# A change to a kernel

A Trainium2 kernel in raw Bass. Each change is traced through the code before it is run; then its result is given, and at the end why.

## The inputs

From the reference program:

~~~python
kernel_name = 'mk_seq_postln_d1_jaxref_r8_af33ec'
_drawn_inputs = setup_inputs
def setup_inputs(seed: int=0):
    np.random.seed(seed)
    _w = jnp.asarray
    def _L0_attn_setup():
        import jax, jax.numpy as jnp
        import numpy as np
        B, S, D = (4, 512, 128)
        key = jax.random.key(seed)
        ks = jax.random.split(key, 7)
        scale = 1.0 / np.sqrt(D)
        return {'x': jax.random.normal(ks[0], (B, S, D), dtype=jnp.float32), 'W_in': jax.random.normal(ks[1], (D, D), dtype=jnp.float32) * scale, 'W_select': jax.random.normal(ks[2], (D, D), dtype=jnp.float32) * scale, 'W_gate': jax.random.normal(ks[3], (D, D), dtype=jnp.float32) * scale, 'W_out': jax.random.normal(ks[4], (D, D), dtype=jnp.float32) * scale, 'W_delta': jax.random.normal(ks[5], (D, D), dtype=jnp.float32) * scale, 'log_a': jax.random.normal(ks[6], (D,), dtype=jnp.float32) * 0.1}
    _L0_attn_in = _L0_attn_setup()
    def _L0_ffn_setup():
        import jax, jax.numpy as jnp
        import numpy as np
        TOPK = 8
        BN_EPS = 1e-05
        key = jax.random.key(seed)
        ks = jax.random.split(key, 5)
        b, n, d = (2, 128, 128)
        h, nk, kd = (8, 32, 128)
        ne = nk * nk
        scale = 0.02
        return {'inputs': jax.random.normal(ks[0], (b, n, d), jnp.float32), 'gamma': jnp.ones((d,), jnp.float32), 'beta': jnp.zeros((d,), jnp.float32), 'w_q': jax.random.normal(ks[1], (2 * h * kd, d), jnp.float32) * scale, 'keys': jax.random.normal(ks[2], (h, nk, 2, kd), jnp.float32) * scale, 'key_in': jax.random.normal(ks[3], (ne, d), jnp.float32) * scale, 'key_out': jax.random.normal(ks[4], (ne, d), jnp.float32) * scale}
    _L0_ffn_in = _L0_ffn_setup()
    _d = {'L0_attn_x': _L0_attn_in['x'], 'L0_attn_W_in': _L0_attn_in['W_in'], 'L0_attn_W_select': _L0_attn_in['W_select'], 'L0_attn_W_gate': _L0_attn_in['W_gate'], 'L0_attn_W_out': _L0_attn_in['W_out'], 'L0_attn_W_delta': _L0_attn_in['W_delta'], 'L0_attn_log_a': _L0_attn_in['log_a'], 'L0_ffn_gamma': _L0_ffn_in['gamma'], 'L0_ffn_beta': _L0_ffn_in['beta'], 'L0_ffn_w_q': _L0_ffn_in['w_q'], 'L0_ffn_keys': _L0_ffn_in['keys'], 'L0_ffn_key_in': _L0_ffn_in['key_in'], 'L0_ffn_key_out': _L0_ffn_in['key_out']}
    _x0 = _d['L0_attn_x']
    _d['L0_attn_x'] = jax.random.normal(jax.random.fold_in(jax.random.key(seed), 1), (4, 1024, 128), dtype=_x0.dtype)
    del _x0
    return _d
def setup_inputs(seed=0):
    import zlib
    import numpy as np
    out = dict(_drawn_inputs(seed))
    spreads = {'L0_ffn_gamma': (1.0, 0.6), 'L0_ffn_beta': (0.0, 0.8)}
    factors = {'L0_attn_log_a': 7.388,
     'L0_ffn_w_q': 8.0,
     'L0_ffn_keys': 8.0,
     'L0_ffn_key_in': 8.0,
     'L0_ffn_key_out': 8.0}
    for name, (base, spread) in spreads.items():
        noise = np.random.default_rng([zlib.crc32(name.encode()), seed]).standard_normal(out[name].shape)
        drawn = base * np.exp(spread * noise) if base else spread * noise
        out[name] = jnp.asarray(drawn.astype(out[name].dtype))
    for name, factor in factors.items():
        out[name] = (out[name] * factor).astype(out[name].dtype)
    return out
~~~

## The kernel

This version passes the check below. Parts that the changes do not touch are left out, as marked.

~~~python
from contextlib import ExitStack
import concourse.bass as bass
from concourse import mybir
ALU = mybir.AluOpType
ACT = mybir.ActivationFunctionType
AX_X = mybir.AxisListType.X
F32 = mybir.dt.float32
F16 = mybir.dt.float16
U16 = mybir.dt.uint16
U32 = mybir.dt.uint32
I32 = mybir.dt.int32
P = 128
# ... lines 13 to 17 left out
def seqffn_kernel(nc, x, w_in, w_select, w_gate, w_out, w_delta, log_a, gamma, beta, w_q, keys,
                  key_in, key_out, out):
    B, S, D = x.shape
    H, NK, _, KD = keys.shape
    NE = NK * NK
    TOPK = 8
    T = B * S // P
    CH = 4
    CW = CH * P
    NCH = T // CH
    GR = 4
    NG = NCH // GR
    ROW_CH = S // CW
    ROWS = 2 * H
    NCAND = 20
    SL = H * TOPK
    JL, JH = 4, NK // 4
    assert D == P and KD == P and NK == 32 and H == 8 and NE == JH * P and GR % ROW_CH == 0
    x_v = x.rearrange("b (n p) d -> p (b n) d", p=P)
    out_v = out.rearrange("b (n p) d -> p (b n) d", p=P)
    with ExitStack() as ctx:
        def sb(name, shape, dt=F32):
            return ctx.enter_context(nc.sbuf_tensor(name, shape, dt))
        def sem(name):
            return ctx.enter_context(nc.semaphore(name))
        psum = ctx.enter_context(nc.psum_tensor("psum", [P, 8 * 512], F32))
        def bank(i):
            return psum[:, i * 512:(i + 1) * 512]
# ... lines 46 to 53 left out
        nat = sb("nat", [P, 17, P])
        trn = sb("trn", [P, 17, P])
        wq = sb("wq", [P, ROWS, P])
        ko = sb("ko", [P, JH, P])
        msim = sb("msim", [P, ROWS * NK])
        xs = sb("xs", [P, GR, CH, P])
        arena = sb("arena", [P, 27648])
        xT, absd, ex1, lnd, relu, sp, decay, tin, sel, gate, states, outg = (
            arena[:, i * GR * CW:(i + 1) * GR * CW].rearrange("p (k w) -> p k w", k=GR) for i in range(12))
        st1 = sb("st1", [P, T, 6])
        mv1 = sb("mv1", [P, T, 2])
        rstd1 = sb("rstd1", [P, T])
        x1 = sb("x1", [P, T, P])
        x1T = sb("x1T", [P, (T + 4) * P])
        bst = sb("bst", [P, NCH, 6])
# ... lines 69 to 71 left out
        RH = 2 * H
        xn = sb("xn", [P, 2, P])
        sims = sb("sims", [P, 2, ROWS, NK])
        vals = sb("vals", [P, 2, RH, TOPK])
        idx = sb("idx", [P, 2, RH, TOPK], U32)
        ixf = sb("ixf", [P, RH, TOPK])
        iyf = sb("iyf", [P, RH, TOPK])
        cand = sb("cand", [P, RH, NCAND])
        code = sb("code", [P, RH, NCAND])
        top = sb("top", [P, RH, TOPK])
        dif = sb("dif", [P, RH, NCAND])
        ex = sb("ex", [P, RH * NCAND])
        marked = sb("marked", [P, RH, NCAND])
        words = sb("words", [P, 2, RH, NCAND])
        picked = sb("picked", [P, 2, RH, TOPK])
        exk = sb("exk", [P, RH, TOPK])
        zsum = sb("zsum", [P, RH])
        zinv = sb("zinv", [P, RH])
        wk = sb("wk", [P, RH, TOPK])
        codes = sb("codes", [P, 2, 2 * SL], U16)
        lists = sb("lists", [P, 4, 2 * SL], F16)
# ... lines 93 to 95 left out
        gl = arena[:, 4096:8192].rearrange("p (j w) -> p j w", j=JH)
        pt = arena[:, 8192:12288].rearrange("p (j w) -> p j w", j=JH)
        hots = arena[:, 12288:12288 + 7 * HW].bitcast(F16)
        hoty = hots[:, 0:2 * HW].rearrange("p (t k s) -> p t k s", k=NK, s=2)
        hotx = hots[:, 2 * HW:6 * HW].rearrange("p (b t k s) -> p b t k s", b=2, k=NK, s=2)
        hotw = hots[:, 6 * HW:14 * HW].rearrange("p (b w t k s) -> p b w t k s", b=2, w=2, k=NK, s=2)
        zf = nat[:, 0:CH, :]
# ... lines 103 to 108 stand in the diff
        picked16 = picked[:, :, :, :].rearrange("p w h k -> p w (h k)").bitcast(U16).rearrange(
            "p w (k s) -> p w k s", s=2)
# ... lines 111 to 118 stand in the diff
        b_lists = bank(7)[:, 0:256].bitcast(F16)
        names = """passed iota_done ld_w ld_wout ld_keys ld_rest ld_x ld_x0 ld_x1 ld_x2 ld_x3 c_ident c_iota c_misc
            w_trn w_evac m_mm m_evac c_cols c_nega
            xT_mm xT_evac z_delta z_in z_sel z_gate abs_done relu_done e_done ln_done sp_raw sp_done decay_done
            tin_done sel_done gate_done upd_done scan_done gated y1_mm x1_sum st1_done mv1_done sd1 rstd1_done
            nrm x1T_mm x1T_evac bst_done x1_copy bmv_done bsd_done bsd_inv bsc_half bsc_mu bsc_done
# ... lines 125 to 131 stand in the diff
        block = ctx.enter_context(nc.Block())
        def wait(eng, name, value):
            if isinstance(value, int) and value <= 0:
                return
            eng.wait_ge(s[name], value)
        def hold(eng, name, value):
            wait(eng, name, value)
            if not isinstance(value, int):
                eng.sem_inc(s["passed"], 1)
        @block.sync
        def _(sp_eng):
            def group(g):
                for k in range(GR):
                    wait(sp_eng, "xT_mm", g * GR + (k + 1 - GR))
                    sp_eng.dma_start(xs[:, k, :, :], x_v[:, bass.ds(g * (GR * CH) + k * CH, CH), :]).then_inc(
                        s[f"ld_x{k}"], 16)
                    if k == 0 and isinstance(g, int):
                        for n, w in enumerate((w_delta, w_in, w_select, w_gate)):
                            sp_eng.dma_start(nat[:, n, :], w).then_inc(s["ld_w"], 16)
            group(0)
            for k in range(B):
                n = T // B
                sp_eng.dma_start(x1[:, k * n:(k + 1) * n, :], x_v[:, k * n:(k + 1) * n, :]).then_inc(s["ld_x"], 16)
            with sp_eng.Fori(1, NG) as g:
                group(g)
            for g in range(2):
                sp_eng.dma_start(nat[:, 5 + 2 * g:7 + 2 * g, :],
                                 keys[4 * g:4 * g + 4].rearrange("h k p d -> (h k) p d")).then_inc(s["ld_keys"], 16)
            for jl in range(JL):
                for dst, src in ((nat[32 * jl:32 * jl + 32, 9:17, :], key_in), (ko[32 * jl:32 * jl + 32, :, :], key_out)):
                    sp_eng.dma_start(dst, src.rearrange("(i l h) d -> l i h d", l=JL, h=JH)[jl]).then_inc(s["ld_keys"], 16)
            sp_eng.dma_start(wq[:, :, :], w_q.rearrange("(r k) d -> k r d", k=P)).then_inc(s["ld_keys"], 16)
            def relayout(q):
                hold(sp_eng, "p_evac", q * 4 + 4)
                wait(sp_eng, "a_done", q * JH)
                for c in range(4):
                    for jl in range(JL):
                        sp_eng.dma_start(pt[32 * jl:32 * jl + 32, :, c * P:(c + 1) * P],
                                         pev[32 * c:32 * c + 32, jl * JH:(jl + 1) * JH, :]).then_inc(s["relaid"], 16)
            def store(q):
                wait(sp_eng, "out_done", q + 1)
                sp_eng.dma_start(out_v[:, bass.ds(q * CH, CH), :], outb[:, :, :]).then_inc(s["stored"], 16)
            relayout(0)
            with sp_eng.Fori(1, NCH) as q:
                relayout(q)
                store(q - 1)
            store(NCH - 1)
            sp_eng.wait_ge(s["stored"], 16 * NCH)
        @block.gpsimd
        def _(pool):
# ... lines 182 to 184 left out
            pool.memset(x1T[:, T * P:(T + 4) * P], 0.0).then_inc(s["c_misc"], 1)
# ... lines 186 to 191 left out
            def update(g, k):
# ... lines 193 to 195 left out
                pool.tensor_tensor(tin[:, k], tin[:, k], sel[:, k], ALU.mult).then_inc(s["upd_done"], 1)
            def gate_out(g, k):
# ... lines 198 to 201 left out
                pool.tensor_tensor(outg[:, k], states[:, k], gate[:, k], ALU.mult).then_inc(s["gated"], 1)
            for k in range(GR):
                update(0, k)
            with pool.Fori(1, NG) as g:
# ... lines 206 to 210 left out
            def x1_back(g):
                for k in range(GR):
                    wait(pool, "nrm", g * GR + (k + 1))
                    pool.tensor_copy(x1[:, bass.ds(g * (GR * CH) + k * CH, CH), :], xs[:, k, :, :]).then_inc(s["x1_copy"], 1)
            x1_back(0)
            with pool.Fori(1, NG) as g:
                x1_back(g)
            def low_part(m, par, hf):
                g = slice(32 * hf, 32 * hf + 32)
                wait(pool, "hoty_done", m * 2 + (hf + 1))
                if hf == 0:
                    wait(pool, "p_mm", m - 1)
                w_lo = listsT[:, 3, 64 * hf:64 * hf + 64].rearrange("p (g s) -> p g s", s=2)
# ... lines 224 to 229 stand in the diff
                pool.tensor_scalar(ixf[:, :, :], idx[:, 0], float(CODE_BASE), float(NK), ALU.add, ALU.mult).then_inc(
                    s["ixf_done"], 1)
                wait(pool, "ixf_done", m + 1)
                wait(pool, "hi_done", m)
                iy = iyf[:, :, :]
                pool.tensor_tensor(code[:, :, 0:8], ixf[:, :, 0:1].to_broadcast([P, RH, 8]), iy, ALU.add)
                pool.tensor_tensor(code[:, :, 8:12], ixf[:, :, 1:2].to_broadcast([P, RH, 4]), iy[:, :, 0:4], ALU.add)
                pool.tensor_tensor(code[:, :, 12:16].rearrange("p h (a b) -> p h a b", a=2),
                                   ixf[:, :, 2:4].unsqueeze(3).to_broadcast([P, RH, 2, 2]),
# ... lines 239 to 267 stand in the diff
            act.dma_start(cols[:, 1:2], gamma.rearrange("(d o) -> d o", o=1)).then_inc(s["ld_rest"], 16)
            act.dma_start(cols[:, 2:3], beta.rearrange("(d o) -> d o", o=1)).then_inc(s["ld_rest"], 16)
            act.dma_start(nat[:, 4, :], w_out).then_inc(s["ld_wout"], 16)
            def weights_out(g):
                lo, hi = W_GROUPS[g]
                act.wait_ge(s["w_trn"], g + 1)
                act.activation(trn[:, lo:hi, :], b_w[g][:, 0:(hi - lo) * P], ACT.Copy).then_inc(s["w_evac"], 1)
# ... lines 275 to 281 stand in the diff
                for k in range(GR):
                    c = g * GR + k
                    wait(act, "z_delta", c + 1)
                    wait(act, "e_done", g)
                    act.activation(absd[:, k], b_delta[k % 2], ACT.Abs).then_inc(s["abs_done"], 1)
                    wait(act, "z_in", c + 1)
                    wait(act, "scan_done", c + 1 - GR)
                    act.activation(tin[:, k], b_in, ACT.Tanh).then_inc(s["tin_done"], 1)
                    wait(act, "z_sel", c + 1)
                    wait(act, "upd_done", c + 1 - GR)
                    act.activation(sel[:, k], b_sel, ACT.Sigmoid).then_inc(s["sel_done"], 1)
                    wait(act, "z_gate", c + 1)
                    wait(act, "gated", c + 1 - GR)
                    act.activation(gate[:, k], b_gate, ACT.Sigmoid).then_inc(s["gate_done"], 1)
            def decays(g):
                wait(act, "abs_done", g * GR + GR)
                wait(act, "ln_done", g * GR)
                act.activation(ex1, absd, ACT.Exp, scale=-1.0).then_inc(s["e_done"], 1)
                wait(act, "e_done", g + 1)
                for k in range(GR):
                    wait(act, "sp_raw", g * GR + (k + 1 - GR))
                    act.activation(lnd[:, k], ex1[:, k], ACT.Ln, bias=1.0).then_inc(s["ln_done"], 1)
                for k in range(GR):
                    c = g * GR + k
                    wait(act, "sp_done", c + 1)
                    wait(act, "scan_done", c + 1 - GR)
# ... lines 308 to 324 stand in the diff
                    act.activation(x1T[:, bass.ds(g * (GR * CW) + k * CW, CW)], b_x1T[k], ACT.Copy).then_inc(
                        s["x1T_evac"], 1)
            x1T_out(0)
            with act.Fori(1, NG) as g:
                x1T_out(g)
            act.wait_ge(s["bmv_done"], 1)
            act.activation(bsd[:, :], bmv[:, 1:2], ACT.Sqrt, bias=eps[:, 0:1]).then_inc(s["bsd_done"], 1)
            act.wait_ge(s["bsc_done"], 1)
            act.wait_ge(s["x1T_evac"], NCH)
            def normed(m):
                wait(act, "sim_mm", m * 2)
                for t in range(2):
                    last = act.activation(xn[:, t], x1T[:, bass.ds(m * (2 * P) + t * P, P)], ACT.Identity,
                                          bias=bsc[:, 1:2], scale=bsc[:, 0:1])
                    last.then_inc(s["xn_done"], 1)
            def sims_out(m):
                for t in range(2):
                    wait(act, "sim_mm", m * 2 + (t + 1))
                    wait(act, "idx_done", m * 2 - 1 + t)
                    act.activation(sims[:, t].rearrange("p r k -> p (r k)"), b_sim[t], ACT.Copy).then_inc(
                        s["sims_ready"], 1)
            def exps(m):
                wait(act, "dif_done", m + 1)
                wait(act, "lo_done", m)
                act.activation(ex[:, :], dif[:, :, :].rearrange("p h c -> p (h c)"), ACT.Exp).then_inc(s["ex_done"], 1)
                wait(act, "ex_done", m + 1)
                wait(act, "picked_done", m)
                act.activation(words16[:, :, :, 0], ex16, ACT.Copy).then_inc(s["lo_done"], 1)
            def convert(m):
                wait(act, "codes_done", m + 1)
                wait(act, "lists_mm", m)
                act.activation(lists[:, 0:2, :], codes[:, :, :], ACT.Copy).then_inc(s["conv_done"], 1)
            def lists_out(m):
                wait(act, "lists_mm", m + 1)
                wait(act, "hot_done", m * 2)
                wait(act, "hotlo_done", m * 2)
                act.activation(listsT[:, :, :].rearrange("p f t -> p (f t)"), b_lists, ACT.Copy).then_inc(s["lists_evac"], 1)
            def p_out(q, pair):
                wait(act, "p_mm", q * 2 + (pair + 1))
                if pair == 0:
                    wait(act, "relaid", q * 256)
                for t in range(2):
# ... lines 367 to 381 stand in the diff
                    p_out(q - 1, 0)
                exps(q * 2)
                sims_out(q * 2 + 1)
# ... lines 385 to 398 stand in the diff
            normed(1)
            quad(0, False, False)
            quad(1, True, False)
            quad(2, True, True)
            with act.Fori(3, NCH) as q:
                quad(q, True, True)
# ... lines 405 to 413 stand in the diff
            dve.tensor_copy(iota[:, :, :, :], iota_i[:, :, :, :]).then_inc(s["iota_done"], 1)
            def evac_x(g, k):
# ... lines 416 to 418 left out
                dve.tensor_copy(xT[:, k], b_xT).then_inc(s["xT_evac"], 1)
            def positive_part(g, k):
# ... lines 421 to 423 left out
                dve.tensor_scalar(relu[:, k], b_delta[k % 2], 0.0, None, ALU.max).then_inc(s["relu_done"], 1)
            def softplus(g, k):
                c = g * GR + k
                wait(dve, "ln_done", c + 1)
                wait(dve, "relu_done", c + 1)
                wait(dve, "decay_done", c + 1 - GR)
                dve.tensor_tensor(sp[:, k], relu[:, k], lnd[:, k], ALU.add).then_inc(s["sp_raw"], 1)
                wait(dve, "sp_raw", c + 1)
                dve.tensor_scalar(sp[:, k], sp[:, k], 1e-4, None, ALU.max).then_inc(s["sp_done"], 1)
            def scan(g, k):
# ... lines 434 to 438 left out
                dve.tensor_tensor_scan(states[:, k], decay[:, k], tin[:, k],
                                       0.0 if k % ROW_CH == 0 else states[:, k - 1, CW - 1:CW],
                                       ALU.mult, ALU.add).then_inc(s["scan_done"], 1)
            def add_y(g, k):
# ... lines 443 to 449 stand in the diff
                    dve.bn_stats(st1[:, tile, :], x1[:, tile, :]).then_inc(s["st1_done"], 1)
            evac_x(0, 0)
# ... lines 452 to 458 left out
            with dve.Fori(1, NG) as g:
                evac_x(g, 0)
                for k in range(GR):
                    if k + 1 < GR:
# ... lines 463 to 471 stand in the diff
                add_y(NG - 1, k)
            dve.wait_ge(s["st1_done"], T)
            dve.tensor_tensor(mv1[:, :, 0], st1[:, :, 1], st1[:, :, 4], ALU.add).then_inc(s["mv1_done"], 1)
            dve.tensor_tensor(mv1[:, :, 1], st1[:, :, 1], st1[:, :, 4], ALU.subtract).then_inc(s["mv1_done"], 1)
            dve.tensor_tensor(rstd1[:, :], st1[:, :, 2], st1[:, :, 5], ALU.add).then_inc(s["mv1_done"], 1)
            dve.wait_ge(s["mv1_done"], 3)
            dve.tensor_scalar(mv1[:, :, 0], mv1[:, :, 0], 0.5, None, ALU.mult).then_inc(s["mv1_done"], 1)
            dve.scalar_tensor_tensor(out=mv1[:, :, 1], in0=mv1[:, :, 1], scalar=0.25, in1=mv1[:, :, 1],
                                     op0=ALU.mult, op1=ALU.mult).then_inc(s["mv1_done"], 1)
            dve.wait_ge(s["mv1_done"], 5)
            dve.scalar_tensor_tensor(out=mv1[:, :, 1], in0=rstd1[:, :], scalar=1.0 / D, in1=mv1[:, :, 1],
                                     op0=ALU.mult, op1=ALU.add).then_inc(s["mv1_done"], 1)
# ... lines 484 to 486 left out
            def norm_x1(g, k):
                wait(dve, "x1T_mm", g * GR + (k + 1 - GR))
                wait(dve, "x1_copy", g * GR + (k + 1 - GR))
                for t in range(CH):
                    n = g * (GR * CH) + (k * CH + t)
                    last = dve.tensor_scalar(xs[:, k, t:t + 1, :], x1[:, bass.ds(n, 1), :], mv1[:, bass.ds(n, 1), 0],
                                             rstd1[:, bass.ds(n, 1)], ALU.subtract, ALU.mult)
                last.then_inc(s["nrm"], 1)
# ... lines 495 to 505 left out
            with dve.Fori(1, NG) as g:
                norm_group(g)
            dve.wait_ge(s["bst_done"], NCH)
# ... lines 509 to 512 left out
            dve.tensor_tensor(bsc[:, 0:1], bsd[:, :], cols[:, 1:2], ALU.mult).then_inc(s["bsc_half"], 1)
            dve.wait_ge(s["bsc_half"], 1)
            dve.tensor_tensor(bsd[:, :], bsc[:, 0:1], bmv[:, 0:1], ALU.mult).then_inc(s["bsc_mu"], 1)
            dve.wait_ge(s["bsc_mu"], 1)
            dve.tensor_tensor(bsc[:, 1:2], cols[:, 2:3], bsd[:, :], ALU.subtract).then_inc(s["bsc_done"], 1)
            def hot_slice(hf):
                return slice(32 * hf, 32 * hf + 32)
            def spread(f, hf):
                v = listsT[:, f, 64 * hf:64 * hf + 64].rearrange("p (g s) -> p g s", s=2)
                return v.unsqueeze(2).to_broadcast([P, 32, NK, 2])
            def hot_y(m, hf):
                wait(dve, "lists_evac", m + 1)
                wait(dve, "hotlo_done", m * 2 - 1 + hf)
                dve.tensor_tensor(hoty[:, hot_slice(hf)], iota[:, 1].unsqueeze(1).to_broadcast([P, 32, NK, 2]),
                                  spread(1, hf), ALU.is_equal).then_inc(s["hoty_done"], 1)
            def hot_x(m, par, hf):
                wait(dve, "p_mm", m - 1)
                dve.tensor_tensor(hotx[:, par, hot_slice(hf)], iota[:, 0].unsqueeze(1).to_broadcast([P, 32, NK, 2]),
                                  spread(0, hf), ALU.is_equal)
            def hot_w(m, par, hf):
# ... lines 533 to 539 stand in the diff
                        p, h = r // H, r % H
                        last = dve.max(vals[:, p, t * H + h, :], sims[:, t, r, :])
                    last.then_inc(s["vals_done"], 1)
                wait(dve, "code_done", m)
                for t in range(2):
                    hold(dve, "vals_done", m * 2 + (t + 1))
                    for r in range(ROWS):
# ... lines 547 to 560 stand in the diff
                hold(dve, "cand_done", m + 1)
# ... lines 562 to 573 stand in the diff
                if hot_before:
                    hot_y(m - 1, 1)
                wait(dve, "code_done", m + 1)
                wait(dve, "marked_done", m + 1)
                for w in range(2):
                    last = dve.scalar_tensor_tensor(
# ... lines 580 to 582 left out
                        op0=ALU.is_lt, op1=ALU.mult)
                last.then_inc(s["hi_done"], 1)
                if hot_before:
                    hot_x(m - 1, hot_par, 1)
                wait(dve, "lo_done", m + 1)
                hold(dve, "hi_done", m + 1)
                for w in range(2):
                    for r in range(RH):
                        last = dve.max(picked[:, w, r, :], words[:, w, r, :])
                last.then_inc(s["picked_done"], 1)
                if hot_before:
                    hot_w(m - 1, hot_par, 1)
                wait(dve, "conv_done", m)
# ... lines 596 to 601 stand in the diff
                                  ALU.bitwise_and).then_inc(s["codes_done"], 1)
# ... lines 603 to 617 stand in the diff
                dve.tensor_tensor(zf[:, :, :], b_y2.rearrange("p (t d) -> p t d", t=CH), x1[:, bass.ds(q * CH, CH), :],
                                  ALU.add).then_inc(s["zf_done"], 1)
                wait(dve, "zf_done", q + 1)
                for t in range(CH):
                    last = dve.bn_stats(st2[:, t, :], zf[:, t, :])
                last.then_inc(s["st2_done"], 1)
                hold(dve, "st2_done", q + 1)
# ... lines 625 to 646 stand in the diff
            with dve.Fori(3, NCH) as q:
                quad(q, True, True)
            for hf in range(2):
                hot_y(T // 2 - 1, hf)
# ... lines 651 to 664 stand in the diff
                last.then_inc(s["w_trn"], 1)
            def turn_x(g, k):
                wait(pe, f"ld_x{k}", g * 16 + 16)
                wait(pe, "xT_evac", g * GR + k)
                for t in range(CH):
                    last = pe.transpose(b_xT[:, t * P:(t + 1) * P], xs[:, k, t, :], ident[:, :])
                last.then_inc(s["xT_mm"], 1)
            def project(g, k):
                c = g * GR + k
                wait(pe, "xT_evac", c + 1)
                for n, (to, done, used, uses) in enumerate((
                        (b_delta[k % 2], "z_delta", "relu_done", c - 1), (b_in, "z_in", "tin_done", c),
                        (b_sel, "z_sel", "sel_done", c), (b_gate, "z_gate", "gate_done", c))):
                    wait(pe, used, uses)
                    pe.matmul(to, trn[:, n, :], xT[:, k], start=True, stop=True).then_inc(s[done], 1)
# ... lines 680 to 688 stand in the diff
                for k in range(GR):
                    if k + 1 < GR:
# ... lines 691 to 709 stand in the diff
                project_out(NG - 1, k)
            pe.wait_ge(s["w_evac"], 5)
            for r in range(ROWS):
                p, h = r // H, r % H
                last = pe.matmul(b_m[:, r * NK:(r + 1) * NK], wq[:, r, :],
                                 trn[:, 5 + 2 * (h // 4) + p, (h % 4) * NK:(h % 4 + 1) * NK], start=True, stop=True)
            last.then_inc(s["m_mm"], 1)
            def turn_x1(g):
                for k in range(GR):
                    wait(pe, "nrm", g * GR + (k + 1))
                    wait(pe, "bst_done", g * GR + (k + 1 - GR))
                    for t in range(CH):
                        last = pe.transpose(b_x1T[k][:, t * P:(t + 1) * P], xs[:, k, t, :], ident[:, :])
                    last.then_inc(s["x1T_mm"], 1)
            turn_x1(0)
            with pe.Fori(1, NG) as g:
                turn_x1(g)
            pe.wait_ge(s["m_evac"], 1)
            pe.wait_ge(s["x1T_evac"], NCH)
            def scores(m):
                for t in range(2):
                    wait(pe, "xn_done", m * 2 + (t + 1))
                    wait(pe, "sims_ready", m * 2 - 1 + t)
                    pe.matmul(b_sim[t], xn[:, t], msim[:, :], start=True, stop=True).then_inc(s["sim_mm"], 1)
            def lists_turned(m):
                wait(pe, "conv_done", m + 1)
                wait(pe, "wlo_done", m + 1)
                wait(pe, "lists_evac", m)
                for f in range(4):
                    last = pe.transpose(b_lists[:, f * P:(f + 1) * P], lists[:, f, :], ident16[:, :])
                last.then_inc(s["lists_mm"], 1)
            def scatter(m, par):
                hold(pe, "p_evac", m * 2)
                for hf in range(2):
                    wait(pe, "hot_done", m * 2 + (hf + 1))
                    hold(pe, "hotlo_done", m * 2 + (hf + 1))
                    for g in range(32):
                        for c in (2 * hf, 2 * hf + 1):
                            tok = 32 * c + g
                            for tile in range(2):
                                rows = slice(64 * tile, 64 * tile + 64)
                                at = 1024 * tile + NK * g
                                for part in range(2):
                                    last = pe.matmul(psum[32 * c:32 * c + 32, at:at + NK],
                                                     hotx[rows, par, tok // 2, :, tok % 2],
# ... lines 755 to 771 stand in the diff
                last.then_inc(s["y2_mm"], 1)
            def quad(q, before, before2):
                if before:
                    lists_turned(q * 2 - 1)
                scores(q * 2 + 1)
                if before2:
                    experts_out(q - 2)
                if before:
                    scatter(q * 2 - 1, 1)
# ... lines 781 to 786 stand in the diff
            scores(0)
            quad(0, False, False)
            quad(1, True, False)
            quad(2, True, True)
            with pe.Fori(3, NCH) as q:
# ... lines 792 to 800 stand in the diff
def kernel(**inputs):
    import numpy as _np
# ... lines 803 to 816 left out
~~~

## The check

Each version is built for the chip and then run in the instruction-level simulator with its race detector on. The run must end, and the outputs must be finite and agree with the reference within bounds. A version can fail by a data race, a semaphore race, a deadlock, NaN or inf, wrong values, a read of memory that it has not written, or a refusal by the build. The simulator fills memory that was never written with NaN and refuses most reads of bytes that still belong to an earlier tile. The race detector takes semaphore waits and drains, with what follows from them, as order. Queue order serves between TensorE's matmuls and transposes, except in the row-tile case below; on another engine it does not order a compute instruction's write after an earlier compute instruction's read, whatever the distance. It also counts as data races, when nothing orders them, two engines on one PSUM bank and 32-partition quadrant, reads included; two matmuls from different row tiles of one tiling mode into one bank and quadrant; and two Pool instructions in which different Q7 cores both read or both write the same 16 partitions, the cores being counted from each operand's start partition. A wait on an engine's compute instruction covers its earlier compute instructions. Most reads of SBUF or PSUM bytes last written under another tensor's name are refused, padding included.

## Change 1, to the kernel above

~~~diff
--- before.py
+++ after.py
@@ -103,6 +103,7 @@
         st2 = sb("st2", [P, CH, 6])
         mv2 = sb("mv2", [P, CH, 2])
         rstd2 = sb("rstd2", [P, CH])
+        nmr2 = sb("nmr2", [P, CH])
         outb = nat[:, CH:2 * CH, :]
         words16 = words[:, :, :, :].rearrange("p w h c -> p w (h c)").bitcast(U16).rearrange(
             "p w (c s) -> p w c s", s=2)
@@ -111,8 +112,9 @@
         ex16 = ex[:, :].bitcast(U16).rearrange("p (c s) -> p s c", s=2)
         exk16 = exk[:, :, :].rearrange("p h k -> p (h k)").bitcast(U16).rearrange(
             "p (k s) -> p s k", s=2)
-        b_xT, b_delta, b_in, b_sel, b_gate, b_y1 = bank(0), (bank(1), bank(2)), bank(3), bank(4), bank(5), bank(6)
-        b_w, b_m = (bank(7), bank(6), bank(7), bank(0), bank(7)), bank(0)
+        b_xT, b_delta, b_in, b_sel, b_gate = bank(0), (bank(1), bank(2)), bank(3), bank(4), bank(5)
+        b_y1 = (bank(6), bank(7))
+        b_w, b_m = (bank(7), bank(6), bank(0), bank(1), bank(2)), bank(0)
         b_x1T = tuple(bank(1 + i) for i in range(GR))
         b_sim, b_y2 = (bank(4), bank(5)), bank(6)
         b_g = tuple(bank(i) for i in range(4))
@@ -125,7 +127,7 @@
             xn_done sim_mm sims_ready vals_done idx_done ixf_done cand_done top_done dif_done ex_done
             lo_done code_done marked_done hi_done picked_done exk_done codes_done z_done zinv_done
             wk_done whi_done wlo_done conv_done lists_mm lists_evac hoty_done hot_done hotlo_done
-            p_mm p_evac relaid g_mm gelu_done a_done y2_mm zf_done st2_done mv2_done sd2 rstd2_done
+            p_mm p_evac relaid g_mm gelu_done a_done tile_done y2_mm zf_done st2_done mv2_done sd2 rstd2_done nmr2_done
             out_done stored""".split()
         s = {n: sem(n) for n in names}
         W_GROUPS = ((0, 4), (4, 5), (5, 9), (9, 13), (13, 17))
@@ -224,6 +226,28 @@
                 pool.tensor_tensor(
                     hotw[:, par, 1, g, :, :], hoty[:, g, :, :],
                     w_lo.unsqueeze(2).to_broadcast([P, 32, NK, 2]), ALU.mult).then_inc(s["hotlo_done"], 1)
+            def candidate_sums(m):
+                wait(pool, "vals_done", m * 2 + 2)
+                wait(pool, "marked_done", m)
+                vx, vy = vals[:, 0], vals[:, 1]
+                pool.tensor_tensor(cand[:, :, 0:8], vx[:, :, 0:1].to_broadcast([P, RH, 8]), vy, ALU.add)
+                pool.tensor_tensor(cand[:, :, 8:12], vx[:, :, 1:2].to_broadcast([P, RH, 4]), vy[:, :, 0:4], ALU.add)
+                pool.tensor_tensor(cand[:, :, 12:16].rearrange("p h (a b) -> p h a b", a=2),
+                                   vx[:, :, 2:4].unsqueeze(3).to_broadcast([P, RH, 2, 2]),
+                                   vy[:, :, 0:2].unsqueeze(2).to_broadcast([P, RH, 2, 2]), ALU.add)
+                pool.tensor_tensor(cand[:, :, 16:20], vx[:, :, 4:8], vy[:, :, 0:1].to_broadcast([P, RH, 4]),
+                                   ALU.add).then_inc(s["cand_done"], 1)
+                wait(pool, "cand_done", m + 1)
+                wait(pool, "ex_done", m)
+                pool.tensor_tensor(dif[:, :, :], cand[:, :, :], cand[:, :, 0:1].to_broadcast([P, RH, NCAND]),
+                                   ALU.subtract).then_inc(s["dif_done"], 1)
+            def halves(m):
+                wait(pool, "lists_mm", m)
+                wait(pool, "wk_done", m + 1)
+                flat = wk[:, :, :].rearrange("p h k -> p (h k)")
+                pool.tensor_copy(lists[:, 2, :], flat).then_inc(s["whi_done"], 1)
+                wait(pool, "whi_done", m + 1)
+                pool.tensor_tensor(lists[:, 3, :], flat, lists[:, 2, :], ALU.subtract).then_inc(s["wlo_done"], 1)
             def candidate_codes(m):
                 hold(pool, "idx_done", m * 2 + 2)
                 pool.tensor_copy(iyf[:, :, :], idx[:, 1])
@@ -239,29 +263,36 @@
                                    iy[:, :, 0:2].unsqueeze(2).to_broadcast([P, RH, 2, 2]), ALU.add)
                 pool.tensor_tensor(code[:, :, 16:20], ixf[:, :, 4:8], iy[:, :, 0:1].to_broadcast([P, RH, 4]),
                                    ALU.add).then_inc(s["code_done"], 1)
-            def weigh(q):
+            def weigh(q, jhs):
                 wait(pool, "relaid", q * 256 + 256)
-                for jh in range(JH):
+                for jh in jhs:
                     wait(pool, "gelu_done", q * JH + (jh + 1))
                     by_token = gl[:, jh].rearrange("p (t c g) -> p t c g", t=CH, c=4)
                     pool.tensor_tensor(by_token, pt[:, jh].rearrange("p (c t g) -> p t c g", c=4, t=CH), by_token,
                                        ALU.mult).then_inc(s["a_done"], 1)
-            def quad(q, before):
+            def quad(q, before, before2):
+                if before2:
+                    weigh(q - 2, range(4, JH))
+                candidate_sums(q * 2)
                 candidate_codes(q * 2)
                 if before:
                     low_part(q * 2 - 1, 1, 0)
                     low_part(q * 2 - 1, 1, 1)
+                halves(q * 2)
+                candidate_sums(q * 2 + 1)
                 candidate_codes(q * 2 + 1)
                 low_part(q * 2, 0, 0)
                 low_part(q * 2, 0, 1)
                 if before:
-                    weigh(q - 1)
-            quad(0, False)
-            with pool.Fori(1, NCH) as q:
-                quad(q, True)
+                    weigh(q - 1, range(4))
+                halves(q * 2 + 1)
+            quad(0, False, False)
+            quad(1, True, False)
+            with pool.Fori(2, NCH) as q:
+                quad(q, True, True)
+            weigh(NCH - 2, range(4, JH))
             low_part(T // 2 - 1, 1, 0)
             low_part(T // 2 - 1, 1, 1)
-            weigh(NCH - 1)
         @block.scalar
         def _(act):
             act.dma_start(cols[:, 0:1], log_a.rearrange("(d o) -> d o", o=1)).then_inc(s["ld_rest"], 16)
@@ -275,7 +306,6 @@
             weights_out(0)
             act.wait_ge(s["ld_rest"], 48)
             act.activation(a_base[:, :], cols[:, 0:1], ACT.Sigmoid).then_inc(s["c_cols"], 1)
-            weights_out(1)
             act.wait_ge(s["c_cols"], 1)
             act.mul(neg_a[:, :], a_base[:, :], -1.0).then_inc(s["c_nega"], 1)
             def gates(g):
@@ -308,17 +338,18 @@
                     act.activation(decay[:, k], sp[:, k], ACT.Exp, scale=neg_a[:, 0:1]).then_inc(s["decay_done"], 1)
             act.wait_ge(s["c_nega"], 1)
             gates(0)
+            weights_out(1)
             decays(0)
             with act.Fori(1, NG) as g:
                 gates(g)
                 decays(g)
             for g in range(2, 5):
                 weights_out(g)
-            act.wait_ge(s["m_mm"], 1)
-            act.activation(msim[:, :], b_m, ACT.Copy).then_inc(s["m_evac"], 1)
             act.wait_ge(s["mv1_done"], 6)
             act.wait_ge(s["c_misc"], 1)
             act.activation(rstd1[:, :], mv1[:, :, 1], ACT.Sqrt, bias=eps[:, 0:1]).then_inc(s["sd1"], 1)
+            act.wait_ge(s["m_mm"], 1)
+            act.activation(msim[:, :], b_m, ACT.Copy).then_inc(s["m_evac"], 1)
             def x1T_out(g):
                 for k in range(GR):
                     wait(act, "x1T_mm", g * GR + (k + 1))
@@ -367,15 +398,23 @@
                     src = psum[:, 1024 * t:1024 * t + 1024].rearrange("p (g j) -> p j g", g=32)
                     at = 64 * pair + 32 * t
                     act.activation(pev[:, :, at:at + 32], src, ACT.Copy, scale=1.0 / W_SCALE).then_inc(s["p_evac"], 1)
-            def gelus(q):
+            def gelus(q, banks=b_g):
                 wait(act, "y2_mm", q)
                 for jh in range(JH):
                     wait(act, "g_mm", q * JH + (jh + 1))
-                    act.activation(gl[:, jh], b_g[jh % 4], ACT.Gelu).then_inc(s["gelu_done"], 1)
+                    act.activation(gl[:, jh], banks[jh % len(banks)], ACT.Gelu).then_inc(s["gelu_done"], 1)
             def spread2(q):
                 wait(act, "mv2_done", q + 1)
+                wait(act, "nmr2_done", q)
                 wait(act, "out_done", q)
                 act.activation(rstd2[:, :], mv2[:, :, 1], ACT.Sqrt, bias=eps[:, 0:1]).then_inc(s["sd2"], 1)
+            def norm_out(q):
+                wait(act, "nmr2_done", q + 1)
+                wait(act, "stored", q * 16)
+                for t in range(CH):
+                    last = act.activation(outb[:, t, :], zf[:, t, :], ACT.Identity, bias=nmr2[:, t:t + 1],
+                                          scale=rstd2[:, t:t + 1])
+                last.then_inc(s["out_done"], 1)
             def quad(q, before, before2):
                 if before:
                     lists_out(q * 2 - 1)
@@ -385,14 +424,17 @@
                 normed(q * 2 + 2)
                 convert(q * 2)
                 lists_out(q * 2)
+                if before:
+                    p_out(q - 1, 1)
+                exps(q * 2 + 1)
+                if before:
+                    gelus(q - 1)
                 if before2:
                     spread2(q - 2)
-                if before:
-                    p_out(q - 1, 1)
-                    gelus(q - 1)
-                exps(q * 2 + 1)
                 sims_out(q * 2 + 2)
                 normed(q * 2 + 3)
+                if before2:
+                    norm_out(q - 2)
                 convert(q * 2 + 1)
             normed(0)
             sims_out(0)
@@ -405,9 +447,11 @@
             lists_out(T // 2 - 1)
             p_out(NCH - 1, 0)
             spread2(NCH - 2)
+            norm_out(NCH - 2)
+            gelus(NCH - 1, b_sim)
             p_out(NCH - 1, 1)
-            gelus(NCH - 1)
             spread2(NCH - 1)
+            norm_out(NCH - 1)
         @block.vector
         def _(dve):
             dve.wait_ge(s["c_iota"], 1)
@@ -443,7 +487,7 @@
                 c = g * GR + k
                 wait(dve, "y1_mm", c + 1)
                 mine = x1[:, bass.ds(g * (GR * CH) + k * CH, CH), :]
-                dve.tensor_tensor(mine, b_y1.rearrange("p (t d) -> p t d", t=CH), mine, ALU.add).then_inc(s["x1_sum"], 1)
+                dve.tensor_tensor(mine, b_y1[k % 2].rearrange("p (t d) -> p t d", t=CH), mine, ALU.add).then_inc(s["x1_sum"], 1)
                 wait(dve, "x1_sum", c + 1)
                 for t in range(CH):
                     tile = bass.ds(g * (GR * CH) + (k * CH + t), 1)
@@ -463,9 +507,12 @@
                         evac_x(g, k + 1)
                     scan(g - 1, k)
                     positive_part(g, k)
-                for k in range(GR):
+                for k in range(2):
                     add_y(g - 1, k)
+                for k in range(GR):
                     softplus(g, k)
+                for k in range(2, GR):
+                    add_y(g - 1, k)
             for k in range(GR):
                 scan(NG - 1, k)
             for k in range(GR):
@@ -533,7 +580,7 @@
                 wait(dve, "hoty_done", m * 2 + (hf + 1))
                 dve.tensor_tensor(hotw[:, par, 0, hot_slice(hf)], hoty[:, hot_slice(hf)], spread(2, hf),
                                   ALU.mult).then_inc(s["hot_done"], 1)
-            def step(m, hot_par, hot_before, finish_quad=None):
+            def step(m, hot_par, hot_before, scale_quad=None):
                 for t in range(2):
                     hold(dve, "sims_ready", m * 2 + (t + 1))
                     for r in range(ROWS):
@@ -547,14 +594,6 @@
                         p, h = r // H, r % H
                         last = dve.max_index(idx[:, p, t * H + h, :], vals[:, p, t * H + h, :], sims[:, t, r, :])
                     last.then_inc(s["idx_done"], 1)
-                vx, vy = vals[:, 0], vals[:, 1]
-                dve.tensor_tensor(cand[:, :, 0:8], vx[:, :, 0:1].to_broadcast([P, RH, 8]), vy, ALU.add)
-                dve.tensor_tensor(cand[:, :, 8:12], vx[:, :, 1:2].to_broadcast([P, RH, 4]), vy[:, :, 0:4], ALU.add)
-                dve.tensor_tensor(cand[:, :, 12:16].rearrange("p h (a b) -> p h a b", a=2),
-                                  vx[:, :, 2:4].unsqueeze(3).to_broadcast([P, RH, 2, 2]),
-                                  vy[:, :, 0:2].unsqueeze(2).to_broadcast([P, RH, 2, 2]), ALU.add)
-                dve.tensor_tensor(cand[:, :, 16:20], vx[:, :, 4:8], vy[:, :, 0:1].to_broadcast([P, RH, 4]),
-                                  ALU.add).then_inc(s["cand_done"], 1)
                 if hot_before:
                     hot_y(m - 1, 0)
                     hot_x(m - 1, hot_par, 0)
@@ -562,12 +601,9 @@
                 for r in range(RH):
                     last = dve.max(top[:, r, :], cand[:, r, :])
                 last.then_inc(s["top_done"], 1)
-                wait(dve, "ex_done", m)
-                wait(dve, "top_done", m + 1)
-                dve.tensor_tensor(dif[:, :, :], cand[:, :, :], top[:, :, 0:1].to_broadcast([P, RH, NCAND]),
-                                  ALU.subtract).then_inc(s["dif_done"], 1)
                 if hot_before:
                     hot_w(m - 1, hot_par, 0)
+                hold(dve, "top_done", m + 1)
                 for r in range(RH):
                     last = dve.match_replace(marked[:, r, :], top[:, r, :], cand[:, r, :], REPLACED)
                 last.then_inc(s["marked_done"], 1)
@@ -596,6 +632,8 @@
                 wait(dve, "picked_done", m + 1)
                 dve.tensor_copy(exk16, picked16[:, :, :, 0]).then_inc(s["exk_done"], 1)
                 dve.tensor_scalar(codes[:, 0, :], picked16[:, 0, :, 1], NK * (NK - 1), None, ALU.bitwise_and)
+                if scale_quad is not None:
+                    scales(scale_quad)
                 wait(dve, "exk_done", m + 1)
                 dve.reduce_sum(zsum[:, :], exk[:, :, :], AX_X).then_inc(s["z_done"], 1)
                 dve.tensor_scalar(codes[:, 1, :], picked16[:, 0, :, 1], NK - 1, None,
@@ -603,15 +641,10 @@
                 wait(dve, "z_done", m + 1)
                 dve.reciprocal(zinv[:, :], zsum[:, :]).then_inc(s["zinv_done"], 1)
                 wait(dve, "zinv_done", m + 1)
+                wait(dve, "wlo_done", m)
                 dve.scalar_tensor_tensor(out=wk[:, :, :], in0=exk[:, :, :], scalar=W_SCALE,
                                          in1=zinv[:, :].unsqueeze(2).to_broadcast([P, RH, TOPK]), op0=ALU.mult,
                                          op1=ALU.mult).then_inc(s["wk_done"], 1)
-                wait(dve, "lists_mm", m)
-                wait(dve, "wk_done", m + 1)
-                flat = wk[:, :, :].rearrange("p h k -> p (h k)")
-                dve.tensor_copy(lists[:, 2, :], flat).then_inc(s["whi_done"], 1)
-                wait(dve, "whi_done", m + 1)
-                dve.tensor_tensor(lists[:, 3, :], flat, lists[:, 2, :], ALU.subtract).then_inc(s["wlo_done"], 1)
             def residual(q):
                 wait(dve, "out_done", q)
                 wait(dve, "y2_mm", q + 1)
@@ -625,22 +658,17 @@
                 for t in range(CH):
                     last = dve.bn_aggr(mv2[:, t, :], st2[:, t, :])
                 last.then_inc(s["mv2_done"], 1)
-            def norm_out(q):
+            def scales(q):
                 wait(dve, "sd2", q + 1)
                 dve.reciprocal(rstd2[:, :], rstd2[:, :]).then_inc(s["rstd2_done"], 1)
                 wait(dve, "rstd2_done", q + 1)
-                wait(dve, "stored", q * 16)
-                for t in range(CH):
-                    last = dve.tensor_scalar(outb[:, t, :], zf[:, t, :], mv2[:, t, 0:1], rstd2[:, t:t + 1],
-                                             ALU.subtract, ALU.mult)
-                last.then_inc(s["out_done"], 1)
+                dve.scalar_tensor_tensor(out=nmr2[:, :], in0=mv2[:, :, 0], scalar=-1.0, in1=rstd2[:, :],
+                                         op0=ALU.mult, op1=ALU.mult).then_inc(s["nmr2_done"], 1)
             def quad(q, before, before2):
                 step(q * 2, 1, before)
                 if before2:
                     residual(q - 2)
-                step(q * 2 + 1, 0, True)
-                if before2:
-                    norm_out(q - 2)
+                step(q * 2 + 1, 0, True, q - 2 if before2 else None)
             quad(0, False, False)
             quad(1, True, False)
             quad(2, True, True)
@@ -651,14 +679,19 @@
                 hot_x(T // 2 - 1, 1, hf)
                 hot_w(T // 2 - 1, 1, hf)
             residual(NCH - 2)
-            norm_out(NCH - 2)
+            scales(NCH - 2)
+            dve.wait_ge(s["relaid"], 256 * NCH)
+            dve.wait_ge(s["gelu_done"], JH * NCH)
+            for t in range(CH):
+                at = slice(t * P, (t + 1) * P)
+                by_token = gl[:, :, at].rearrange("p j (c g) -> p j c g", c=4)
+                dve.tensor_tensor(by_token, pt.rearrange("p j (c t g) -> p j t c g", c=4, t=CH)[:, :, t], by_token,
+                                  ALU.mult).then_inc(s["tile_done"], 1)
             residual(NCH - 1)
-            norm_out(NCH - 1)
+            scales(NCH - 1)
         @block.tensor
         def _(pe):
             def weights(g):
-                if g >= 2:
-                    pe.wait_ge(s["w_evac"], g - 1)
                 lo, hi = W_GROUPS[g]
                 for n in range(lo, hi):
                     last = pe.transpose(b_w[g][:, (n - lo) * P:(n - lo + 1) * P], nat[:, n, :], ident[:, :])
@@ -680,9 +713,9 @@
             def project_out(g, k):
                 c = g * GR + k
                 wait(pe, "gated", c + 1)
-                wait(pe, "x1_sum", c)
+                wait(pe, "x1_sum", c - 1)
                 for t in range(CH):
-                    last = pe.matmul(b_y1[:, t * P:(t + 1) * P], outg[:, k, t * P:(t + 1) * P], trn[:, 4, :],
+                    last = pe.matmul(b_y1[k % 2][:, t * P:(t + 1) * P], outg[:, k, t * P:(t + 1) * P], trn[:, 4, :],
                                      start=True, stop=True)
                 last.then_inc(s["y1_mm"], 1)
             def projections(g):
@@ -691,19 +724,21 @@
                         turn_x(g, k + 1)
                     project(g, k)
             pe.wait_ge(s["c_ident"], 2)
+            turn_x(0, 0)
             pe.wait_ge(s["ld_w"], 64)
             weights(0)
-            turn_x(0, 0)
+            pe.wait_ge(s["w_evac"], 1)
+            projections(0)
             pe.wait_ge(s["ld_wout"], 16)
             weights(1)
-            pe.wait_ge(s["w_evac"], 1)
-            projections(0)
+            pe.wait_ge(s["w_evac"], 2)
             with pe.Fori(1, NG) as g:
                 turn_x(g, 0)
                 projections(g)
                 for k in range(GR):
                     project_out(g - 1, k)
             pe.wait_ge(s["ld_keys"], 16 * 11)
+            pe.wait_ge(s["relu_done"], NCH)
             for g in range(2, 5):
                 weights(g)
             for k in range(GR):
@@ -755,17 +790,20 @@
                                                      hotw[rows, par, part, tok // 2, :, tok % 2],
                                                      start=(part == 0), stop=(part == 1))
                 last.then_inc(s["p_mm"], 1)
-            def experts_in(q):
-                wait(pe, "p_evac", q * 4 + 4)
+            def experts_in(q, banks=b_g):
+                n = len(banks)
                 for jh in range(JH):
-                    if jh >= 4:
-                        wait(pe, "gelu_done", q * JH + (jh - 3))
-                    pe.matmul(b_g[jh % 4], trn[:, 9 + jh, :],
+                    if jh >= n:
+                        wait(pe, "gelu_done", q * JH + (jh + 1 - n))
+                    pe.matmul(banks[jh % n], trn[:, 9 + jh, :],
                               x1T[:, bass.ds(q * CW, CW)], start=True, stop=True).then_inc(s["g_mm"], 1)
-            def experts_out(q):
-                wait(pe, "a_done", q * JH + JH)
+            def experts_out(q, by_tile=False):
+                if not by_tile:
+                    wait(pe, "a_done", q * JH + JH)
                 wait(pe, "zf_done", q)
                 for t in range(CH):
+                    if by_tile:
+                        wait(pe, "tile_done", t + 1)
                     for jh in range(JH):
                         last = pe.matmul(b_y2[:, t * P:(t + 1) * P],
                                          gl[:, jh, t * P:(t + 1) * P], ko[:, jh, :], start=(jh == 0), stop=(jh == JH - 1))
@@ -781,6 +819,7 @@
                 lists_turned(q * 2)
                 scores(q * 2 + 2)
                 if before:
+                    wait(pe, "p_evac", (q - 1) * 4 + 4)
                     experts_in(q - 1)
                     wait(pe, "gelu_done", (q - 1) * JH + JH)
                 scatter(q * 2, 0)
@@ -792,9 +831,10 @@
                 quad(q, True, True)
             lists_turned(T // 2 - 1)
             experts_out(NCH - 2)
+            pe.wait_ge(s["sims_ready"], T + 2)
+            experts_in(NCH - 1, b_sim)
             scatter(T // 2 - 1, 1)
-            experts_in(NCH - 1)
-            experts_out(NCH - 1)
+            experts_out(NCH - 1, by_tile=True)
 _INS = ['L0_attn_x', 'L0_attn_W_in', 'L0_attn_W_select', 'L0_attn_W_gate', 'L0_attn_W_out', 'L0_attn_W_delta',
         'L0_attn_log_a', 'L0_ffn_gamma', 'L0_ffn_beta', 'L0_ffn_w_q', 'L0_ffn_keys', 'L0_ffn_key_in',
         'L0_ffn_key_out']
~~~

### Trace

1. Hunks in order.
- New SBUF `nmr2`; new semaphores `tile_done`, `nmr2_done`.
- `b_y1` becomes banks (6, 7); `b_w` becomes (7, 6, 0, 1, 2); `b_m` stays bank 0.
- Pool gains `candidate_sums` (`cand`, `dif`) and `halves` (`lists[:, 2:4]`); `weigh` is split into jh 0-3 and 4-7; the last weigh leaves Pool.
- ACT: `weights_out(1)` moves after `gates(0)`; the `msim` copy moves after `sd1`; `norm_out` arrives; the tail `gelus` uses `b_sim`.
- DVE: `add_y` uses `b_y1[k % 2]`; loop reordered; `scales` added; the last weigh is done per tile.
- PE: `weights` loses its `w_evac` wait; start reordered; `relu_done` wait added; tail reordered.

2. Sizes: T = 32, NCH = 8, NG = 2, GR = 4, JH = 8.

3. Start of PE. `turn_x(0, 0)` writes bank 0, `weights(0)` bank 7, then `w_evac` ≥ 1. `weights(1)` writes bank 6, untouched so far. PE waits `w_evac` ≥ 2, which ACT gives after `gates(0)`; that needs `projections(0)` and, on DVE, `evac_x` and the relu. No cycle. `project_out` first writes banks 6 and 7 after `w_evac` ≥ 2, so both evacuations are over and `trn[:, 4]` is ready.

4. `weights(2..4)` into banks 0, 1, 2. Bank 0's last reader is `evac_x` c = 7; `project(1, 3)` waited `xT_evac` ≥ 8. Banks 1 and 2 are read by ACT's Abs and DVE's relu. `relu_done` ≥ 8 covers DVE. Is Abs c = 7 (bank 2) covered? In `project`, `wait(pe, "tin_done", c)` at c = 7 covers Abs only to c = 6. `project_out(0, k)` waits on `gated` ≤ 4, earlier still. But Abs and relu read one bank from two engines, so an order between them is needed; the waits of `positive_part` (lines 421-423) are left out. `project` waits only on `relu_done` c − 1 before reusing the bank, and Abs c − 2 is covered there by `tin_done`, so the printed lines do not settle it. This stays open on unseen lines.

5. `b_m`, bank 0: `pe.wait_ge(s["w_evac"], 5)` precedes the `m_mm` matmuls, covering ACT's read of group 2. `turn_x1` writes banks 1-4 after the same wait. The `msim` copy reads bank 0 later; PE waits `m_evac` ≥ 1 before any scatter. Cycle test: ACT `weights_out(2..4)` needs `w_trn` 5, which needs `relu_done` 8; DVE's relu for g = 1 comes before `add_y(0, ·)` and needs only `projections(1)`. Clear.

6. `b_y1`. `project_out` c waits `x1_sum` ≥ c − 1, the add of c − 2, the same bank as GR is even. c = 4 waits 3, bank 6's reader c = 2. DVE order: `add_y` 0, 1, softplus 4-7, `add_y` 2, 3; `st1_done` counts are unchanged. Softplus needs `ln_done` from `decays(1)`, which needs `gates(1)`, which needs `gated` ≤ 4; none depends on `add_y` 2.

7. `candidate_sums(m)` reads `vals` after `vals_done` ≥ 2m + 2. Does DVE's `max` of step m + 1 overwrite `vals` too early? Step m held `cand_done` m + 1 first. Writes of `cand` wait `marked_done` m, covering `max` and `match_replace`. Pool's own `dif` read of `cand` at m − 1: ACT's exp waits `dif_done` m, `lo_done` m follows, DVE waits `lo_done` m in step m − 1, and `vals_done` 2m + 2 comes after. `dif` write waits `ex_done` m. `cand[:, :, 0]` is the sum of the two largest values, equal to `top[:, :, 0]`. `match_replace` keeps its order by `hold(dve, "top_done", m + 1)`. All operands are fp32 SBUF from partition 0.

8. `halves(m)`: `wk_done` m + 1 before the read; `lists_mm` m before the writes; DVE's next `wk` write waits `wlo_done` m + 1. The copy writes F16 from fp32, and the subtract mixes fp32 with F16; the Trainium skill, "GPSIMD Engine Reference", says the ordinary elementwise path computes in fp32, and `low_part` is its neighbour with F16 operands. Whether the builder checks more, the Trainium skill does not say.

9. `weigh` counts. Pool gives `a_done` 4 in quad q + 1 and 4 in quad q + 2; totals 8q + 8 in order; 56 after `weigh(6, 4..7)`. Consumers: `relayout(q)` waits 8q (max 56); `experts_out(q)` 8q + 8 for q ≤ 6 (56). Both reachable.

10. Cycle test, quad Q. PE: `lists_turned(2Q−1)` needs `wlo_done` 2Q, from `halves(2Q−1)` at the end of Pool quad Q − 1, behind `weigh(Q−2, 0..3)`. That needs `relaid` for Q − 2 and `gelu_done` 8(Q−2) + 4. `relayout(Q−2)` needs `p_evac` 4(Q−2) + 4 (ACT quad Q − 1, `p_out(·, 1)`) and `a_done` 8(Q−2) (start of Pool quad Q − 1). ACT's `gelus(Q−2)` now follows `exps(2Q−1)`, which needs `dif_done` 2Q from `candidate_sums(2Q−1)`, placed before the `low_part` and `weigh` calls; it needs `vals_done`, from `sims_out(2Q−1)`, earlier on ACT. `low_part(2Q−2, 0, 0)` waits `p_mm` 2Q − 3, from an earlier scatter. SP order: `relayout(q)`, then `store(q−1)`, which blocks on `out_done` q, given in ACT quad q + 1; `relayout(q+1)` is first needed late in Pool quad q + 2. `p_out(q, 0)` waits `relaid` 256q, issued before `store(q−1)`. `norm_out(q−2)` needs `scales(q−2)` in step 2q + 1, which needs `sd2`, issued before it, and `stored` 16(q−2), older. `scales` sits after `lo_done`, given before `gelus`. `convert(2q+1)` follows. No loop closes.

11. `norm_out` and `scales`. `rstd2`: ACT writes after `nmr2_done` q and `out_done` q; DVE inverts after `sd2`; `nmr2` write follows `sd2` q + 1, hence `out_done` q. `residual(q)` waits `out_done` q before `zf`; `mv2` overwrite follows through the same wait, since `out_done` q follows `nmr2_done` q. `outb` waits `stored`. Value: z·rstd − mean·rstd. `nmr2` is written before its first read.

12. Tail. PE: `experts_out(6)` needs `a_done` 56 and `zf_done` 6. `sims_ready` total: `scores` runs for m = 0..16, 34 = T + 2, so banks 4 and 5 are free. `experts_in(7, b_sim)` waits `gelu_done` 56 + jh − 1 for jh ≥ 2, the read of jh − 2. ACT reaches `gelus(7)` after `norm_out(6)`, which needs DVE's `hot_*(15)`, `residual(6)`, `scales(6)`; `hot_x` needs `p_mm` 14, earlier. `stored` 96 needs `store(5)`, after `relayout(6)`, and before `relayout(7)`. `gelus(7)` waits `y2_mm` 7 before writing `gl`. `scatter(15)` holds `p_evac` 30, given by `p_out(7, 0)`; it writes banks 0-3 while ACT reads 4 and 5. The last gelu reads of `b_g` were waited in quad 7. `p_out(7, 1)` makes `p_evac` 32, so `relayout(7)` runs.

13. DVE weigh: `relaid` 2048 and `gelu_done` 64 first. Shapes: `[p, j, c, g]` on both sides, three free dims; token t·128 + c·32 + g matches Pool's mapping. PE tile t reads only `gl` columns of tile t after `tile_done` t + 1; later tiles write disjoint columns. `zf_done` 7 frees bank 6.

14. Weighing. No fault follows from the printed lines. The riskiest new access is `weights(4)` into bank 2 after Abs c = 7, resting on `pe.wait_ge(s["relu_done"], NCH)` and the unseen waits of `positive_part`; next come Pool's F16 ops. A pass is forecast.

Verdict before the run: it passes the check (chance of passing: 70 in 100).

### Result

The version failed with a data race.

~~~text
RaceCondition: Single-core race (core 0)
WRITE(nat) without proper synchronization with prior op READ(nat) which is PE instruction #5, but this WRITE is only synchronized with PE instructions through #4. The current op is SDMA packets on HWDGE queue of SP (qSPDynamicHW) engines 0,1,2,3,4,5,6,7,8,9,10,11,12,13,14,15 (#13 on engine 0).
Prior Instruction I-2850 :  PE Matmult wait:S[ld_w]>=64 out=[dt.float32@psum_set+3584:[[4096, 128], [1, 128]]] in=[dt.float32@ident_set:[[128, 128], [1, 128]], dt.float32@nat_set:[[2176, 128], [1, 128]]] start_tensor_calc=True stop_tensor_calc=True is_transpose=True tile_size=(128, 128) tile_position=(0, 0) 
Current Instruction I-71 :  SP DMACopy out=[dt.float32@nat_set:[[2176, 128], [1, 128]]] in=[dt.float32@in_L0_attn_W_delta_dram_set:[[128, 128], [1, 128]]] queue=qSPDynamicHW mode=Copy oob_is_err=True cce_op=AluOpType.bypass single_packet=False ant_dge_precooked=True  update:S[ld_w]+=16
~~~

## Trying a fix

The message sets a write of `W_delta` into `nat[:, 0, :]` by SP after PE's #5, the first transpose of `weights(0)`, which had waited `ld_w` for 64, all four first loads. So the write must be a second load. The loop over `g` from 1 to NG = 2 runs once; its `g` evidently passes `isinstance(g, int)`, and `group(1)` loads the weights again. Its `xs` load waits `xT_mm` 1. Formerly `turn_x(0, 0)` followed `weights(0)`, so that count covered the reads. The change puts its four transposes first: order stops at #4, as printed. A repair must order or drop the reload. Dropping it is best: only the first load is needed, and `turn_x` can stay first. No other printed load has this guard.

~~~diff
--- before.py
+++ after.py
@@ -148,5 +148,5 @@
                     sp_eng.dma_start(xs[:, k, :, :], x_v[:, bass.ds(g * (GR * CH) + k * CH, CH), :]).then_inc(
                         s[f"ld_x{k}"], 16)
-                    if k == 0 and isinstance(g, int):
+                    if k == 0 and isinstance(g, int) and g == 0:
                         for n, w in enumerate((w_delta, w_in, w_select, w_gate)):
                             sp_eng.dma_start(nat[:, n, :], w).then_inc(s["ld_w"], 16)
~~~

With `g == 0` the four weight loads go out once, so no later write meets the transposes of `weights(0)`, and `ld_w` ends at 64, the count that PE waits for. No printed wait needs more. The `xs` loads keep their `xT_mm` waits. The remaining risk is a fault that the early stop hid: Pool's F16 halves, bank 2 after Abs, or the new tail. The printed waits appear to close these, so a pass is likelier. Chance of passing: 80 in 100.

The patched version passed the check.

The pass confirms the second load: `and g == 0` changes nothing unless the loop's `g` passes `isinstance(g, int)`. The fault is cured, not hidden; nothing needed is given up, and `turn_x(0, 0)` stays first. `residual` later writes `zf = nat[:, 0:CH, :]` over the same bytes, but it first waits on `y2_mm`, which PE gives after those transposes. The forecast's "The printed waits appear to close these" goes too far for bank 2: no printed wait orders Abs c = 7 before `weights(4)`, so that order rests on the left-out lines of `positive_part`. The patched version was not run on a chip.

## Why change 1 failed

The check's rule decides: a wait on an engine's compute instruction covers that instruction and its earlier compute instructions, and nothing behind it. In the passing kernel `weights(0)` stood before `turn_x(0, 0)`, so the wait of `group(1)`, 1·4 + 1 − 4 = 1 on `xT_mm`, covered the reads of `nat[:, 0:4]` without naming them. No other printed wait stood between those reads and the reload.

On a chip the reload rewrites identical values. Its increments can now also count toward `ld_w` ≥ 64, and the Trainium skill, "DMA: Bandwidth & Descriptors", warns that DMAs sharing a semaphore can fill a count before the earlier data has landed. Not run; harm is unclear.

The trace in hindsight. Step 3 fell short, though its sentence is true: "`turn_x(0, 0)` writes bank 0, `weights(0)` bank 7, then `w_evac` ≥ 1." It followed the PSUM outputs of the swapped calls but not their input `nat`, nor what `xT_mm` ≥ 1 had covered before the swap. No step visited SP's `group`, so the trace assumed that `nat[:, 0:4]` is loaded once.

The printed code gave grounds for doubt: the load is guarded by a type test, `isinstance(g, int)`, and step 2 had NG = 2, a one-trip `Fori(1, NG)`. That `g` is an int there is not printed; the runs bear it out. The case could have been worked by hand with the guard true.

Step 14's "No fault follows from the printed lines" was therefore too strong, and the verdict of a pass was wrong. The risks it named, bank 2 after Abs and Pool's F16 ops, stand unchanged in the patched version, and the simulator reported neither. The counts in steps 9 and 12 (56, 34, 30) hold. Step 10's "placed before the `low_part` and `weigh` calls" is too broad: in that quad `candidate_sums(2Q−1)` precedes `low_part(2Q−2, ...)` and `weigh(Q−2, range(4))`, but follows `weigh(Q−3, range(4, JH))`, `low_part(2Q−3, ...)` and `halves(2Q−2)`. Step 5's "needs only `projections(1)`" is too narrow: on DVE `scan(0, k)` stands before `positive_part(1, k)`, so that relu also waits for the scan. Neither has a part in the failure.

To carry over. When two calls on one engine are swapped, list every wait on the semaphore of the call that moved earlier, and check which reads, writes and waits of the other call that wait used to cover. Where a line is guarded by `isinstance(g, int)`, trace a one-trip `Fori` with the guard true as well as false.
